# A change to a kernel

A Trainium2 kernel in raw Bass for eight cores. Each change is traced through the code before it is run; then its result is given, and at the end why.

## The inputs

From the reference program:

~~~python
kernel_name = 'mk_adaln_d1_jaxref_1024_5c5384'
~~~

The reference program's inputs, by name, type and shape, before any split over the cores:

~~~text
L0_attn_x: float32 [8, 4096, 1024]
L0_attn_W_qkv: float32 [1024, 3072]
L0_attn_b_qkv: float32 [3072]
L0_attn_ln_w: float32 [1024]
L0_attn_ln_b: float32 [1024]
L0_ffn_router_w: float32 [1024, 4]
L0_ffn_router_b: float32 [4]
L0_ffn_load_balancer: float32 [4]
L0_ffn_sw_w1: float32 [1024, 4096]
L0_ffn_sw_w3: float32 [1024, 4096]
L0_ffn_sw_w2: float32 [4096, 1024]
L0_ffn_me_eq_w: float32 [1024, 1024]
L0_ffn_me_eq_b: float32 [1024]
L0_ffn_me_wv: float32 [1024, 1024]
L0_ffn_me_bv: float32 [1024]
L0_ffn_me_wo: float32 [1024, 1024]
L0_ffn_me_bo: float32 [1024]
L0_ffn_me_c1w: float32 [1024, 2048]
L0_ffn_me_c1b: float32 [2048]
L0_ffn_me_c2w: float32 [2048, 1024]
L0_ffn_me_c2b: float32 [1024]
L0_ffn_ce_syn_w: float32 [1024, 1024]
L0_ffn_ce_syn_b: float32 [1024]
L0_ffn_ce_wv: float32 [1024, 1024]
L0_ffn_ce_bv: float32 [1024]
L0_ffn_ce_wo: float32 [1024, 1024]
L0_ffn_ce_bo: float32 [1024]
L0_ffn_ce_n1g: float32 [1024]
L0_ffn_ce_n1b: float32 [1024]
L0_ffn_ce_f1w: float32 [1024, 2048]
L0_ffn_ce_f1b: float32 [2048]
L0_ffn_ce_f2w: float32 [2048, 1024]
L0_ffn_ce_f2b: float32 [1024]
L0_ffn_ce_n2g: float32 [1024]
L0_ffn_ce_n2b: float32 [1024]
L0_ffn_ce_gen_w: float32 [1024, 1024]
L0_ffn_ce_gen_b: float32 [1024]
L0_ffn_ml_w1: float32 [1024, 4096]
L0_ffn_ml_b1: float32 [4096]
L0_ffn_ml_w2: float32 [4096, 1024]
L0_ffn_ml_b2: float32 [1024]
L0_c: float32 [8, 1024]
L0_wmod: float32 [1024, 6144]
~~~

## The kernel

This version passes the check below. Parts that the changes do not touch are left out, as marked.

~~~python
import contextlib
import itertools
import numpy as np
import ml_dtypes
import concourse.bass as bass
import concourse.mybir as mybir
from concourse.bass_utils import run_bass_kernel_spmd
F32 = mybir.dt.float32
BF16 = mybir.dt.bfloat16
AF = mybir.ActivationFunctionType
ALU = mybir.AluOpType
B, T, D = 8, 4096, 1024
NQ = 4
TQ = T // NQ
FC = D // 128
EPS = 1e-5
SCALE = 1.0 / 512.0
RINV = 1.0 / 1024.0
# ... lines 19 to 22 left out
V_BQ, V_BK, V_BV = 16, 17, 18
# ... lines 24 to 26 left out
DC_CAPL, DC_CBPL, DC_GA, DC_GB, DC_GW, DC_GB2 = 0, 8, 16, 24, 32, 40
NSLOT = 8
SLOT = 2048
STEPS = 48
class Counts:
    def __init__(self):
        self.now = {}
        self.value = {}
        self.counting = True
    def sig(self, sem, key=None, by=1):
        self.now[sem] = self.now.get(sem, 0) + by
        if key is not None:
            self.value[sem, key] = self.now[sem]
        return by
    def at(self, sem, key):
        return self.value.get((sem, key), 1) if self.counting else self.value[sem, key]
    def rewind(self):
        self.now = {}
        self.counting = False
class Nothing:
    def _same(self, *a, **k):
        return self
    wait_ge = then_inc = matmul = transpose = activation = dma_start = _same
# ... lines 50 to 56 stand in the diff
def build_nc():
    nc = bass.Bass("TRN2", target_bir_lowering=False)
    din = {}
    def dt_in(name, shape, dtype=F32):
        din[name] = nc.dram_tensor(name, shape, dtype, kind="ExternalInput").ap()
        return din[name]
    x_in = dt_in("x_fm", [D, T])
    c_in = dt_in("c_fm", [128, FC])
    for nm, n in SLOTS.items():
        dt_in(nm, [n, 128, SLOT])
    for nm in WHOLE:
        dt_in(nm, [128, 8192])
    router_in = dt_in("router", [128, 32])
    rb_in = dt_in("rb", [1, 4])
    lb_in = dt_in("lb", [1, 4])
    vecs_in = dt_in("vecs_fm", [128, 27, 8])
    bvrow_in = dt_in("bvrow", [1, D])
    ones_in = dt_in("ones_bf", [128, 128], BF16)
    ident_in = dt_in("ident", [128, 128])
    mask_in = dt_in("mask", [128, 384])
    hot_in = dt_in("hot", [4, 512], BF16)
    fused_sc = {nm: nc.dram_tensor(nm + "_sc", [n, 128, SLOT], BF16, kind="Internal").ap()
                for nm, n in FUSED.items()}
    x1_sc = nc.dram_tensor("x1_sc", [8, 128, 4096], F32, kind="Internal").ap()
    h2_sc = nc.dram_tensor("h2_sc", [8, 128, 4096], BF16, kind="Internal").ap()
# ... lines 82 to 85 left out
    with es:
# ... lines 87 to 103 left out
        vecs = sbt("vecs_s", [128, 27, 8])
        modc = sbt("modc", [128, 48])
        dcols = sbt("dcols", [128, 48])
        gsign = sbt("gsign", [128, 4, 8])
        ones = sbt("ones_s", [128, 128], BF16)
        sums = sbt("sums", [128, 128], BF16)
        ident = sbt("ident_s", [128, 128])
        identb = sbt("identb", [128, 128], BF16)
        mask = sbt("mask_s", [128, 384])
        hot = sbt("hot_s", [4, 512], BF16)
        w4 = sbt("w4", [4, 1024], BF16)
        routw = sbt("routw", [128, 8, 4], BF16)
# ... lines 116 to 122 left out
        epsc = sbt("epsc", [128, 1])
        cfm = sbt("cfm", [128, FC])
        silc = sbt("silc", [128, FC], BF16)
        bhl = sbt("bhl", [128, 8, 8, 2], BF16)
        bcol = sbt("bcol", [128, 8, 8])
        wkb = sbt("wkb", [128, 8], BF16)
# ... lines 129 to 135 stand in the diff
        S = {n: es.enter_context(nc.semaphore(n)) for n in names}
        C = Counts()
        acc = accs[:, :].rearrange("p (fc t) -> p fc t", t=1024)
        hbuf = hbufs[:, :].rearrange("p (fc t) -> p fc t", t=1024)
        u = us[:, :].rearrange("p (k t) -> p k t", t=1024)
        xh = xzs[:, :].rearrange("p (fc t) -> p fc t", t=512)
        z = xzs[:, :].bitcast(BF16).rearrange("p (fc t) -> p fc t", t=1024)
        acc16 = accs[:, :].bitcast(BF16)
        rrow, rrbf = wq[0:1, 0:8], stmp[0:1, 0, 0:8]
        bvrow, bvrbf = gtmp[0:1, :, :], grow[0:1, 0, :]
# ... lines 146 to 149 left out
        kT, synL, mwo = matrix(acc16[:, 0:8192]), matrix(acc16[:, 8192:16384]), matrix(acc16[:, 8192:16384])
        cwv, e1t = matrix(us[:, 0:8192]), matrix(us[:, 0:8192])
        f1t, e2t = matrix(us[:, 8192:16384]), matrix(us[:, 8192:16384])
        mwv = matrix(hbufs[:, :])
        whole = {"kT": kT, "cwv": cwv, "synL": synL, "mwv": mwv, "mwo": mwo}
        image = {"m0": images(hbufs[:, :], 4), "m2": images(acc16[:, 0:8192], 4),
                 "m1": images(acc16[:, 0:16384], 8)}
        ckc, b2c, t1c, t1m, t2m, bqk = [bcol[:, i, :] for i in range(6)]
        c0c = bcol[:, 6, 0:1]
        BHL = {"bk": 0, "bq": 1, "bqk": 2, "bs": 3, "t1c": 4, "be": 5, "t1m": 6, "t2m": 7}
        def half(n):
            return slice(n * 512, (n + 1) * 512)
        loads, ringpos = [], {}
        bank_of = {}
# ... lines 164 to 184 left out
        def tensor(t):
            turn = {"F": 0, "A": 0}
            frees = {}
            def claim(i, key):
                bank_of[key] = i
# ... lines 190 to 192 left out
                return P[i]
            def take(kind, key, evac):
                i = turn[kind] % 4 if kind == "F" else 4 + turn[kind] % 2
                turn[kind] += 1
                p = claim(i, key)
                frees[i] = (evac, key)
                return p
            def weights(key, n):
                if C.counting:
                    ringpos[key] = sum(1 for k in loads if k[1] not in WHOLE)
                    loads.append(key)
                t.wait_ge(wsem(key), wcount(key))
# ... lines 205 to 213 stand in the diff
                    m = t.matmul(p[:, cols], lhs(k), rhs(k), start=k == 0, stop=k == n - 1)
                m.then_inc(S["mm"], C.sig("mm", key))
            def stat(key, fc, mean_rhs, sq_rhs, bm, bq):
                if fc == 0:
                    claim(bm, key + ("mean",))
                    claim(bq, key + ("meansq",))
                t.matmul(P[bm][:], sums[:], mean_rhs, start=fc == 0, stop=fc == 7)
                t.matmul(P[bq][:], sums[:], sq_rhs, start=fc == 0, stop=fc == 7).then_inc(
                    S["mm"], C.sig("mm", key + ("stat", fc)))
            def attention(hh):
                held = {}
                for s in range(STEPS):
# ... lines 226 to 233 left out
                    if 13 <= s <= 16:
# ... lines 235 to 255 left out
                        if s == 16:
                            key = (hh, "keyb")
                            t.wait_ge(S["dve"], C.at("dve", "wkb16"))
# ... lines 259 to 306 left out
            def modulation(first, last):
                for mc in range(first, last):
                    if mc % 2 == 0:
                        w = weights((0, "wmod", mc // 2), 256)
                    key = ("mod", mc)
                    off = (mc % 2) * 128
                    group(take("F", key, "dve"), lambda k: w[:, k, off:off + 128],
# ... lines 314 to 330 stand in the diff
                            for c in range(4):
                                mt = t.matmul(p[:, c * 128:(c + 1) * 128],
# ... lines 333 to 346 stand in the diff
            def column(key, tiles, src, nout):
                t.wait_ge(S["dve"], C.at("dve", ("hl", src)))
                p = take("F", key, "dve")
                for m in range(nout):
                    lw = tiles(m)
                    for k in range(8):
                        mt = t.matmul(p[:, 2 * m:2 * m + 2], lw[k], bhl[:, BHL[src], k, :],
                                      start=k == 0, stop=k == 7)
# ... lines 355 to 404 stand in the diff
                if q + 1 < NQ:
                    work = itertools.chain(attention(2 * q + 2), attention(2 * q + 3))
                def router(k):
                    if k == 1:
                        key = (q, "logits")
                        p = take("F", key, "dve")
                        t.wait_ge(S["routw"], 16)
                        for t8 in range(8):
                            for kc in range(8):
                                m = t.matmul(p[:, t8 * 4:(t8 + 1) * 4],
                                             hbuf[:, kc, t8 * 128:(t8 + 1) * 128], routw[:, kc, :],
                                             start=kc == 0, stop=kc == 7)
                        m.then_inc(S["mm"], C.sig("mm", key))
                    if k == 12:
                        t.wait_ge(S["dve"], C.at("dve", (q, "wq", 3)))
                        for n in range(2):
                            key = (q, "w4", n)
                            p = take("F", key, "dve")
                            for i in range(4):
                                t8 = 4 * n + i
                                m = t.transpose(p[0:4, i * 128:(i + 1) * 128],
                                                wq[:, t8 * 4:(t8 + 1) * 4], ident[:])
                            m.then_inc(S["mm"], C.sig("mm", key))
                    if 14 <= k <= 21:
                        e, n = (k - 14) // 2, k % 2
                        key = (q, "grow", e, n)
                        p = take("F", key, "act")
                        t.wait_ge(S["dve"], C.at("dve", (q, "w4", n)))
                        t.matmul(p[:], hot[:, e * 128:(e + 1) * 128], w4[:, half(n)], start=True,
                                 stop=True).then_inc(S["mm"], C.sig("mm", key))
                def e0_hidden(part):
                    for c in range(16):
                        if c % 2 == 0:
                            i = part * 8 + c // 2
# ... lines 439 to 444 stand in the diff
                                      lambda k: hbuf[:, k, half(n)], key)
                            if c % 2 == 1 and n == 1:
                                release((q, "w1", i))
                                release((q, "w3", i))
                            if part == 0:
                                router(2 * c + n)
                            next(work, None)
                def out_stage(nm, part, last_hidden):
                    for fc in range(8):
                        w = weights((q, nm, part * 8 + fc), 128)
                        for n in range(2):
                            key = (q, nm, part, fc, n)
                            p = take("F", key, "dve")
                            for k in range(16):
                                if fc == 0 and k in (0, 8, 14, 15):
                                    sem, hid = last_hidden
                                    c = {0: 7, 8: 13, 14: 14, 15: 15}[k]
                                    t.wait_ge(S[sem], C.at(sem, (q, hid, part, c, n)))
# ... lines 463 to 468 left out
                def project(nm, nchunks, rhs, evac, first, between):
                    for c in range(nchunks):
# ... lines 471 to 473 left out
                        for n in range(2):
                            key = (q, nm, first // 8, c, n)
                            group(take("F", key, evac), lambda k: w[:, k, off:off + 128],
                                  lambda k: rhs[:, k, half(n)], key)
# ... lines 478 to 480 left out
                def norm_stat(nm, fc):
                    for n in range(2):
                        sem = "act" if nm == "n2" else "dve"
                        t.wait_ge(S[sem], C.at(sem, (q, nm, "sq", fc, n)))
                        bm, bq = (6, 7) if n == 0 else (4, 5)
                        stat((q, nm, n), fc, z[:, fc, half(n)], sq[:, (2 * fc + n) % 4, :], bm, bq)
# ... lines 487 to 493 stand in the diff
                for left in work:
                    pass
                def stats_behind(nm):
                    def between(c):
                        if c:
# ... lines 499 to 507 left out
                project("m2", 8, hbuf, "act", 0, stats_behind("n1"))
                project("m1", 16, hbuf, "act", 0, last_stat("n1"))
# ... lines 510 to 535 left out
        def scalar(s):
            def sig(key):
                return C.sig("act", key)
# ... lines 539 to 545 left out
            def attention(hh):
                for st in range(STEPS):
                    if st <= 3:
                        s.wait_ge(S[f"xload{st}"], 16 * (hh + 1))
# ... lines 550 to 554 left out
                    if st == 5:
                        s.wait_ge(S["mm"], C.at("mm", (hh, "ln1", "stat", 7)))
                        s.activation(var[:, 0, :], P[6][:], AF.Square).then_inc(
# ... lines 558 to 560 left out
                    if 9 <= st <= 12:
                        if st == 9 and hh:
                            s.wait_ge(S["h2st"], 16 * hh)
                        for fc in (2 * st - 18, 2 * st - 17):
                            s.wait_ge(S["dve"], C.at("dve", (hh, "ln1", "mul", fc)))
                            s.activation(hA[:, fc, :], xb[:, fc % 4, :], AF.Identity,
                                         bias=modc[:, fc:fc + 1],
                                         scale=dcols[:, DC_CAPL + fc:DC_CAPL + fc + 1]).then_inc(
                                S["act"], sig((hh, "h1", fc)))
                    if 13 <= st <= 16:
                        if st == 13 and hh == 0:
                            s.wait_ge(S["dve"], C.at("dve", ("ck", 1)))
                        for i in (2 * st - 26, 2 * st - 25):
                            s.wait_ge(S["mm"], C.at("mm", (hh, "k", i)))
                            for first, cnt, slot in segments(hh):
                                s.activation(kring[:, slot:slot + cnt, i, :],
# ... lines 577 to 579 left out
                                             AF.Identity, bias=ckc[:, i:i + 1]).then_inc(
                                    S["act"], sig((hh, "k", i)))
                    if 20 <= st <= 23:
                        for dc in (2 * st - 40, 2 * st - 39):
                            s.wait_ge(S["mm"], C.at("mm", (hh, "o", dc)))
                            s.activation(hA[:, dc, :], P[bank_of[hh, "o", dc]][:], AF.Copy).then_inc(
                                S["act"], sig((hh, "o", dc)))
                    if st == 26:
                        s.wait_ge(S["mm"], C.at("mm", (hh, "lna", "stat", 7)))
                        s.activation(var[:, 0, :], P[6][:], AF.Square).then_inc(
                            S["act"], sig((hh, "lna", "msq")))
                        s.activation(meanb[:, 0, :], P[6][:], AF.Copy).then_inc(
# ... lines 592 to 603 left out
                    if st == 39:
                        s.wait_ge(S["mm"], C.at("mm", (hh, "ln2", "stat", 7)))
                        s.activation(var[:, 0, :], P[6][:], AF.Square).then_inc(
                            S["act"], sig((hh, "ln2", "msq")))
                    if st == 41:
                        rstd_of((hh, "ln2"), 0)
                    if 43 <= st <= 46:
                        for fc in (2 * st - 86, 2 * st - 85):
                            s.wait_ge(S["dve"], C.at("dve", (hh, "ln2", "mul", fc)))
                            s.activation(hA[:, fc, :], xb[:, fc % 4, :], AF.Identity,
                                         bias=modc[:, 24 + fc:25 + fc],
# ... lines 615 to 622 stand in the diff
                        p = P[bank_of[key]][:]
                        if image_of is None:
                            out = image[nm][:, 2 * j:2 * j + 2, m, :]
                            p = p.rearrange("p (i n) -> p i n", n=256)
# ... lines 627 to 658 stand in the diff
                S["act"], sig(("gate", 1)))
            def ffn(q):
                work = iter(())
                if q + 1 < NQ:
                    work = itertools.chain(attention(2 * q + 2), attention(2 * q + 3))
                def router(k):
# ... lines 665 to 668 left out
                    if 14 <= k <= 21:
# ... lines 670 to 674 left out
                        s.activation(grow[:, e, half(n)], P[bank_of[key]][:], AF.Copy).then_inc(
                            S["act"], sig(key))
                def evac(key, out, func, bias):
                    s.wait_ge(S["mm"], C.at("mm", key))
                    s.activation(out, P[bank_of[key]][:], func, bias=bias).then_inc(
# ... lines 680 to 690 left out
                for part in range(2):
                    for c in range(16):
                        for n in range(2):
# ... lines 694 to 699 left out
                            s.activation(stmp[:, i % 4, :], P[bank_of[key]][:], AF.Silu).then_inc(
# ... lines 701 to 708 left out
                if q + 1 < NQ:
                    s.wait_ge(S["x1st"], 16 * (2 * q + 4))
# ... lines 711 to 738 left out
        def vector(v):
            def done(key):
                v.wait_ge(S["dve"], C.at("dve", key))
            def sig(key):
                return C.sig("dve", key)
            def attention(hh):
# ... lines 745 to 756 left out
                def variance(nm, after):
                    v.wait_ge(S["act"], C.at("act", (hh, nm, after)))
                    v.tensor_tensor(var[:, 0, :], P[7][:], var[:, 0, :], ALU.subtract).then_inc(
                        S["dve"], sig((hh, nm, "var")))
                for s in range(STEPS):
# ... lines 762 to 774 left out
                    if 13 <= s <= 16:
                        for i in (2 * s - 26, 2 * s - 25):
                            dv, tt = i // 4, i % 4
                            v.wait_ge(S["mm"], C.at("mm", (hh, "v", i)))
                            v.tensor_add(vring[:, ring6(hh, tt), half(dv)],
                                         P[bank_of[hh, "v", i]][:], bvrows[:, half(dv)]).then_inc(
                                S["dve"], sig((hh, "v", i)))
                    if s == 16:
                        v.wait_ge(S["mm"], C.at("mm", (hh, "keyb")))
                        for first, cnt, slot in segments(hh):
                            v.tensor_scalar(keyb[:, slot:slot + cnt],
                                            P[bank_of[hh, "keyb"]][:, first:first + cnt], c0c, None,
                                            ALU.add).then_inc(S["dve"], sig((hh, "keyb")))
                    if 17 <= s <= 19:
                        done((hh, "keyb"))
                        for j in (2 * s - 34, 2 * s - 33):
# ... lines 791 to 796 left out
                            v.scalar_tensor_tensor(sT[:, S_AT[j]:S_AT[j] + n],
                                                   P[bank_of[hh, "s", j]][:, 0:n],
                                                   keyb[:, slot:slot + 1], mask[:, o:o + n],
                                                   ALU.add, ALU.mult).then_inc(
# ... lines 801 to 810 left out
                    if 29 <= s <= 36:
# ... lines 812 to 820 left out
                        v.scalar_tensor_tensor(tmp, tmp, dcols[:, DC_GW + fc:DC_GW + fc + 1],
                                               rstd[:, 0, :], ALU.mult, ALU.mult).then_inc(
                            S["dve"], sig((hh, "x1 mul", fc)))
                        done((hh, "x1 mul", fc))
                        v.scalar_tensor_tensor(xh[:, fc, :], tmp,
                                               dcols[:, DC_GB2 + fc:DC_GB2 + fc + 1], xh[:, fc, :],
                                               ALU.add, ALU.add).then_inc(
# ... lines 828 to 833 left out
            def high_low(nm, src):
                hl = bhl[:, BHL[nm]]
                v.tensor_copy(hl[:, :, 0], src).then_inc(S["dve"], sig(("high", nm)))
                done(("high", nm))
                v.tensor_tensor(hl[:, :, 1], src, hl[:, :, 0], ALU.subtract).then_inc(
                    S["dve"], sig(("hl", nm)))
            def column(key, out, first, nout):
                v.wait_ge(S["mm"], C.at("mm", key))
                ps = P[bank_of[key]]
                if first is None:
                    v.tensor_copy(out, ps[:, 0:2 * nout:2]).then_inc(S["dve"], sig((key, "high")))
                else:
                    v.tensor_tensor(out, ps[:, 0:2 * nout:2], first, ALU.add).then_inc(
                        S["dve"], sig((key, "high")))
                done((key, "high"))
                v.tensor_tensor(out, ps[:, 1:2 * nout:2], out, ALU.add).then_inc(S["dve"], sig(key))
            def modulation(first, last):
                for mc in range(first, last):
                    v.wait_ge(S["mm"], C.at("mm", ("mod", mc)))
                    v.tensor_copy(modc[:, mc:mc + 1], P[bank_of["mod", mc]][:, 0:1]).then_inc(
                        S["dve"], sig(("mod", mc)))
                done(("mod", last - 1))
            def gate_column(gi, src0, dst):
                sgn, mag = gsign[:, 2 * gi, :], gsign[:, 2 * gi + 1, :]
                v.tensor_single_scalar(sgn, modc[:, src0:src0 + 8], 0.0, ALU.is_ge).then_inc(
                    S["dve"], sig(("ge", gi)))
                done(("ge", gi))
                v.tensor_scalar(sgn, sgn, 2.0, 1.0, ALU.mult, ALU.subtract).then_inc(
                    S["dve"], sig(("sgn", gi)))
                v.wait_ge(S["act"], C.at("act", ("gate", gi)))
                v.tensor_scalar_max(mag, mag, 0.25).then_inc(S["dve"], sig(("mag", gi)))
# ... lines 865 to 909 stand in the diff
                         vecs[:, V_LNW, :]).then_inc(S["dve"], sig("gw"))
# ... lines 911 to 944 stand in the diff
            gate_column(1, 40, DC_GB)
            def ffn(q):
                work = iter(())
                if q + 1 < NQ:
                    work = itertools.chain(attention(2 * q + 2), attention(2 * q + 3))
                waiting = []
                turn = {"gate": 0}
                def add_waiting():
                    key, g, fc, n = waiting.pop()
                    done(key)
                    v.scalar_tensor_tensor(acc[:, fc, half(n)], gtmp[:, g, :],
                                           dcols[:, DC_GB + fc:DC_GB + fc + 1], acc[:, fc, half(n)],
                                           ALU.mult, ALU.add).then_inc(
# ... lines 958 to 960 left out
                def gate(key, e, bias):
# ... lines 962 to 964 left out
                    if turn["gate"] == 0:
                        v.wait_ge(S["x1load"], 32 * (q + 1))
# ... lines 967 to 970 left out
                    if bias is None:
                        v.tensor_mul(gtmp[:, g, :], P[bank_of[key]][:], grow[:, e, half(n)]).then_inc(
                            S["dve"], sig(key))
                    else:
                        v.scalar_tensor_tensor(gtmp[:, g, :], P[bank_of[key]][:],
                                               vecs[:, bias, fc:fc + 1], grow[:, e, half(n)],
                                               ALU.add, ALU.mult).then_inc(S["dve"], sig(key))
# ... lines 978 to 980 left out
                    waiting.append((key, g, fc, n))
# ... lines 982 to 998 left out
                def router(k):
                    if k == 2:
                        v.wait_ge(S["mm"], C.at("mm", (q, "logits")))
                        for e in range(4):
                            v.tensor_scalar(lw(e), P[bank_of[q, "logits"]][:, e:32:4],
                                            rbl[:, e:e + 1], None, ALU.add).then_inc(
# ... lines 1005 to 1039 left out
                    if k == 13:
                        for n in range(2):
                            v.wait_ge(S["mm"], C.at("mm", (q, "w4", n)))
                            v.tensor_copy(w4[:, half(n)], P[bank_of[q, "w4", n]][0:4, :]).then_inc(
                                S["dve"], sig((q, "w4", n)))
                def norm(nm, c, g, b):
# ... lines 1046 to 1059 left out
                    if 4 <= c <= 11:
# ... lines 1061 to 1066 left out
                        for n in range(2):
                            done((q, nm, "mul", fc, n))
                            v.tensor_scalar(z[:, fc, half(n)], xb[:, (2 * fc + n) % 4, :],
                                            vecs[:, g, fc:fc + 1], vecs[:, b, fc:fc + 1],
                                            ALU.mult, ALU.add).then_inc(
                                S["dve"], sig((q, nm, "out", fc, n)))
                for part in range(2):
                    for c in range(16):
                        for n in range(2):
                            i = 2 * c + n
                            v.wait_ge(S["act"], C.at("act", (q, "u1", part, c, n)))
                            v.wait_ge(S["mm"], C.at("mm", (q, "u3", part, c, n)))
                            key = (q, "u", part, c, n)
                            v.tensor_mul(u[:, c, half(n)], stmp[:, i % 4, :],
                                         P[bank_of[q, "u3", part, c, n]][:]).then_inc(
# ... lines 1082 to 1089 left out
                for fc in range(8):
                    for n in range(2):
                        v.wait_ge(S["act"], C.at("act", (q, "m2", 0, fc, n)))
                        if fc >= 2:
                            v.wait_ge(S["mm"], C.at("mm", (q, "n1", n, "stat", fc - 2)))
                        v.tensor_mul(sq[:, (2 * fc + n) % 4, :], z[:, fc, half(n)],
                                     z[:, fc, half(n)]).then_inc(
# ... lines 1097 to 1100 left out
                for fc in range(8):
                    for n in range(2):
                        key = (q, "f2", 0, fc, n)
                        v.wait_ge(S["mm"], C.at("mm", key))
                        v.scalar_tensor_tensor(z[:, fc, half(n)], P[bank_of[key]][:],
                                               vecs[:, V_F2B, fc:fc + 1], z[:, fc, half(n)],
                                               ALU.add, ALU.add).then_inc(S["dve"], sig(key))
# ... lines 1108 to 1117 left out
        def gpsimd(g):
            g.dma_start(out=routw[:, :, :].rearrange("p k e -> p (k e)"), in_=router_in[:]).then_inc(
                S["routw"], 16)
            for key in loads:
                q, nm, j = key
                if nm in WHOLE:
                    if nm == "mwv":
                        g.wait_ge(S["m0st"], 16)
                    if nm == "mwo":
                        g.wait_ge(S["mm"], C.at("mm", ("m2", 1, 7)))
# ... lines 1128 to 1133 left out
                if nm in FUSED:
                    g.wait_ge(S[nm + "st"], 16)
                src = fused_sc[nm] if nm in FUSED else din[nm]
                o = (i % NSLOT) * SLOT
                g.dma_start(out=wring[:, o:o + SLOT], in_=src[j]).then_inc(
                    S[f"wslot{i % NSLOT}"], 16)
        def sync(y):
# ... lines 1141 to 1145 left out
            def attended(hh):
                y.wait_ge(S["dve"], C.at("dve", (hh, "x1", 7)))
                y.dma_start(out=x1_sc[hh], in_=xzs[:, :]).then_inc(S["x1st"], 16)
                if hh == 1 or hh % 2 == 0:
                    y.wait_ge(S["x1st"], 16 * (hh + 1))
                    for i in range(4):
                        y.wait_ge(S["dve"], C.at("dve", (hh, "ln2", "sub", 2 * i + 1)))
                        load_x(hh + 1, i)
# ... lines 1154 to 1180 stand in the diff
                if q + 1 < NQ:
                    attended(2 * q + 2)
                    attended(2 * q + 3)
                if q + 2 < NQ:
                    y.wait_ge(S["mm"], C.at("mm", (q, "gen", 0, 7, 1)))
                    for i in range(4):
# ... lines 1187 to 1193 stand in the diff
                                in_=acc[:, fc, :]).then_inc(S["ystore"], 16)
                y.wait_ge(S["ystore"], 128 * (q + 1))
                if q + 1 < NQ:
                    load_x1(q + 1)
        for program in (tensor, scalar, vector, gpsimd, sync):
            program(Nothing())
# ... lines 1200 to 1208 left out
def _columns(w, kc, n):
    w = np.asarray(w)
    r, c = w.shape
    b = w.reshape(r // (kc * 128), kc, 128, c // n, n).transpose(3, 0, 2, 1, 4)
    return np.ascontiguousarray(b).reshape(-1, 128, kc * n)
# ... lines 1214 to 1217 left out
def _host_inputs(inputs):
# ... lines 1219 to 1231 left out
    vecs = np.stack([np.asarray(r, dtype=np.float32) for r in vec_rows])
    vecs_fm = np.ascontiguousarray(vecs.reshape(27, 8, 128).transpose(2, 0, 1))
    p = np.arange(128)[:, None]
    i = np.arange(128)[None, :]
    mask = np.concatenate([i >= p, np.ones((128, 128), bool), i < p], axis=1)
    hot = np.zeros((4, 512), dtype=ml_dtypes.bfloat16)
    for e in range(4):
        hot[e, e * 128:(e + 1) * 128] = 1
    def whole(w):
        return _columns(w, 8, 1024)[0]
    shared = dict(
# ... lines 1243 to 1249 stand in the diff
        w1=_columns(f["sw_w1"], 8, 256), w3=_columns(f["sw_w3"], 8, 256), w2=_outputs(f["sw_w2"]),
        c2=_outputs(f["me_c2w"]), f1=_columns(f["ce_f1w"], 8, 256), f2=_outputs(f["ce_f2w"]),
        gen=_columns(f["ce_gen_w"], 8, 256), ml1=_columns(f["ml_w1"], 8, 256),
        ml2=_outputs(f["ml_w2"]), router=_columns(f["router_w"], 8, 4)[0],
        rb=f["router_b"].reshape(1, 4), lb=f["load_balancer"].reshape(1, 4),
        vecs_fm=vecs_fm, bvrow=np.ascontiguousarray(bqkv[2048:3072]).reshape(1, 1024),
        ones_bf=np.ones((128, 128), dtype=ml_dtypes.bfloat16),
        ident=np.eye(128, dtype=np.float32),
        mask=np.ascontiguousarray(mask.astype(np.float32) * np.float32(SCALE)), hot=hot,
    )
    in_maps = []
    for b in range(B):
        m = dict(shared)
        m["x_fm"] = np.ascontiguousarray(np.asarray(x[b]).T)
        m["c_fm"] = np.ascontiguousarray(np.asarray(c[b]).reshape(8, 128).T)
        in_maps.append(m)
# ... lines 1266 to 1274 left out
~~~

## The check

Each version is built for the chip and then run in the instruction-level simulator with its race detector on. The run must end, and the outputs must be finite and agree with the reference within bounds. A version can fail by a data race, a semaphore race, a deadlock, NaN or inf, wrong values, a read of memory that it has not written, or a refusal by the build. The simulator fills memory that was never written with NaN and refuses most reads of bytes that still belong to an earlier tile. The race detector takes semaphore waits and drains, with what follows from them, as order. Queue order serves between TensorE's matmuls and transposes, except in the row-tile case below; on another engine it does not order a compute instruction's write after an earlier compute instruction's read, whatever the distance. It also counts as data races, when nothing orders them, two engines on one PSUM bank and 32-partition quadrant, reads included; two matmuls from different row tiles of one tiling mode into one bank and quadrant; and two Pool instructions in which different Q7 cores both read or both write the same 16 partitions, the cores being counted from each operand's start partition. A wait on an engine's compute instruction covers its earlier compute instructions. Most reads of SBUF or PSUM bytes last written under another tensor's name are refused, padding included.

## Change 1, to the kernel above

~~~diff
--- before.py
+++ after.py
@@ -50,7 +50,7 @@
     tensor_copy = tensor_tensor = tensor_mul = tensor_add = tensor_scalar = _same
     tensor_scalar_add = tensor_scalar_max = tensor_single_scalar = _same
     scalar_tensor_tensor = reciprocal = memset = _same
-SLOTS = {"wmod": 24, "qT": 4, "synT": 4, "cwo": 4, "eqT": 4, "c1": 8, "wv": 4, "w1": 16, "w3": 16,
+SLOTS = {"wmod": 24, "qT": 4, "cwo": 4, "eqT": 4, "c1": 8, "wv": 4, "w1": 16, "w3": 16,
          "w2": 16, "c2": 8, "f1": 8, "f2": 8, "gen": 4, "ml1": 16, "ml2": 16}
 FUSED = {"m0": 4, "m1": 8, "m2": 4}
 WHOLE = ("kT", "cwv", "synL", "mwv", "mwo")
@@ -129,7 +129,7 @@
         b1c = sbt("b1c", [128, 16])
         keyb = sbt("keyb", [128, 6])
         P = [es.enter_context(nc.psum_tensor(f"p{i}", [128, 512], F32)) for i in range(8)]
-        names = ["mm", "act", "dve", "const", "ystore", "x1load", "h2load", "x1st", "h2st", "routw"]
+        names = ["mm", "act", "dve", "const", "ystore", "x1load", "h2load0", "h2load1", "x1st", "h2st", "routw"]
         names += [f"xload{i}" for i in range(4)]
         names += [nm + "st" for nm in FUSED] + [nm + "ld" for nm in WHOLE]
         names += [f"wslot{i}" for i in range(NSLOT)]
@@ -205,9 +205,11 @@
                 return wview(key, n)
             def release(key):
                 C.value["mm", ("slot", ringpos[key])] = C.now["mm"]
+            def ahead(nm):
+                if C.counting and (0, nm, 0) not in loads:
+                    loads.append((0, nm, 0))
             def whole_weight(nm):
-                if C.counting:
-                    loads.append((0, nm, 0))
+                ahead(nm)
                 t.wait_ge(S[nm + "ld"], 16)
             def group(p, lhs, rhs, key, n=8, cols=slice(0, 512)):
                 for k in range(n):
@@ -314,17 +316,17 @@
                           lambda k: silc[:, k:k + 1], key, cols=slice(0, 1))
                     if mc % 2 == 1:
                         release((0, "wmod", mc // 2))
-            def product(nm, lhs, rhs_of, nblocks, work, steps, extra=None):
-                for j in range(nblocks):
-                    if rhs_of is None:
-                        rhs = None
-                    else:
+            def product(nm, lhs, rhs_of, blocks, work, steps, extra=None):
+                count = 0
+                ringed = isinstance(rhs_of, str)
+                for j in blocks:
+                    if ringed:
                         rhs = [weights((0, rhs_of, 2 * j + kh), 512) for kh in range(2)]
                     for m in range(8):
                         key = (nm, j, m)
                         p = take("F", key, "act")
                         for k in range(8):
-                            r = e1t[:, k, half(j)] if rhs is None else rhs[k // 4][:, k % 4, :]
+                            r = rhs[k // 4][:, k % 4, :] if ringed else rhs_of[:, k, half(j)]
                             mt = t.matmul(p[:], lhs[:, k, m * 128:(m + 1) * 128], r, start=k == 0,
                                           stop=k == 7 and extra is None)
                         if extra is not None:
@@ -333,14 +335,15 @@
                                               extra[:, j * 4 + c, m * 128:(m + 1) * 128],
                                               identb[:], start=False, stop=c == 3)
                         mt.then_inc(S["mm"], C.sig("mm", key))
-                        if j * 8 + m < steps:
+                        if count < steps:
                             next(work)
-                    if rhs_of in COLUMN_OF:
+                            count += 1
+                    if ringed and rhs_of in COLUMN_OF:
                         nm_of, src = COLUMN_OF[rhs_of]
                         column((nm_of, j),
                                lambda m: [rhs[k // 4][:, k % 4, m * 128:(m + 1) * 128]
                                           for k in range(8)], src, 4)
-                    if rhs_of is not None:
+                    if ringed:
                         release((0, rhs_of, 2 * j))
                         release((0, rhs_of, 2 * j + 1))
             COLUMN_OF = {"qT": ("ck", "bk"), "cwo": ("b2", "t1c"), "c1": ("b1", "t2m")}
@@ -355,50 +358,62 @@
                 mt.then_inc(S["mm"], C.sig("mm", key))
             def of_whole(w):
                 return lambda m: [w[:, k, m * 128:(m + 1) * 128] for k in range(8)]
-            t.wait_ge(S["const"], C.at("const", "all"))
-            t.wait_ge(S["dve"], C.at("dve", "rows"))
-            p = take("F", "rb", "dve")
-            t.matmul(p[:, 0:4], ones[0:1, :], rrbf[:, 0:4], start=True, stop=False)
-            t.matmul(p[:, 0:4], ones[0:1, :], rrbf[:, 4:8], start=False, stop=True).then_inc(
-                S["mm"], C.sig("mm", "rb"))
-            for h in range(2):
-                t.matmul(take("F", ("bv", h), "dve")[:], ones[0:1, :], bvrbf[:, half(h)],
-                         start=True, stop=True).then_inc(S["mm"], C.sig("mm", ("bv", h)))
-            t.wait_ge(S["act"], C.at("act", "silc"))
-            modulation(0, 16)
+            def bias_rows():
+                t.wait_ge(S["dve"], C.at("dve", "rows"))
+                p = take("F", "rb", "dve")
+                t.matmul(p[:, 0:4], ones[0:1, :], rrbf[:, 0:4], start=True, stop=False)
+                t.matmul(p[:, 0:4], ones[0:1, :], rrbf[:, 4:8], start=False, stop=True).then_inc(
+                    S["mm"], C.sig("mm", "rb"))
+                for h in range(2):
+                    t.matmul(take("F", ("bv", h), "dve")[:], ones[0:1, :], bvrbf[:, half(h)],
+                             start=True, stop=True).then_inc(S["mm"], C.sig("mm", ("bv", h)))
+            def key_constant():
+                t.wait_ge(S["dve"], C.at("dve", ("hl", "bqk")))
+                p = take("F", "c0", "dve")
+                for k in range(8):
+                    for part in range(2):
+                        m = t.matmul(p[:, 0:1], ones[:], bhl[:, BHL["bqk"], k, part:part + 1],
+                                     start=k + part == 0, stop=k + part == 8)
+                m.then_inc(S["mm"], C.sig("mm", "c0"))
+            def run(work, steps):
+                for s in range(steps):
+                    next(work)
             a = attention(0)
             whole_weight("kT")
-            product("m0", kT, "qT", 2, a, 13)
+            product("m0", kT, "qT", range(2), a, 8)
+            t.wait_ge(S["act"], C.at("act", "silc"))
+            modulation(0, 8)
+            ahead("cwv")
+            modulation(8, 16)
+            ahead("synL")
+            run(a, 5)
             column("wkb", of_whole(kT), "bq", 8)
-            t.wait_ge(S["dve"], C.at("dve", ("hl", "bqk")))
-            p = take("F", "c0", "dve")
-            for k in range(8):
-                for part in range(2):
-                    m = t.matmul(p[:, 0:1], ones[:], bhl[:, BHL["bqk"], k, part:part + 1],
-                                 start=k + part == 0, stop=k + part == 8)
-            m.then_inc(S["mm"], C.sig("mm", "c0"))
+            key_constant()
+            bias_rows()
+            run(a, 4)
+            ahead("mwv")
             whole_weight("cwv")
-            product("f1t", cwv, "synT", 2, a, 0)
+            whole_weight("synL")
+            product("f1t", cwv, synL, range(1), a, 8)
+            modulation(16, 24)
+            product("f1t", cwv, synL, range(1, 2), a, 8)
             column("t1c", of_whole(cwv), "bs", 8)
-            modulation(16, 24)
-            for s in range(13, 17):
-                next(a)
-            whole_weight("synL")
             t.wait_ge(S["act"], C.at("act", ("f1t", 1, 7)))
-            product("m2", f1t, "cwo", 2, a, 16, synL)
+            product("m2", f1t, "cwo", range(1), a, 8, synL)
             modulation(24, 40)
+            product("m2", f1t, "cwo", range(1, 2), a, 7, synL)
+            ahead("mwo")
             whole_weight("mwv")
-            product("e1t", mwv, "eqT", 2, a, 15)
+            a = attention(1)
+            product("e1t", mwv, "eqT", range(2), a, 13)
             column("t1m", of_whole(mwv), "be", 8)
-            a = attention(1)
+            run(a, 4)
             whole_weight("mwo")
             t.wait_ge(S["act"], C.at("act", ("e1t", 1, 7)))
-            product("e2t", mwo, None, 2, a, 13)
+            product("e2t", mwo, e1t, range(2), a, 16)
             column("t2m", of_whole(mwo), "t1m", 8)
-            for s in range(13, 17):
-                next(a)
             t.wait_ge(S["act"], C.at("act", ("e2t", 1, 7)))
-            product("m1", e2t, "c1", 4, a, 31)
+            product("m1", e2t, "c1", range(4), a, 15)
             modulation(40, 48)
             def ffn(q):
                 work = iter(())
@@ -439,6 +454,8 @@
                             w1, w3 = weights((q, "w1", i), 256), weights((q, "w3", i), 256)
                         off = (c % 2) * 128
                         for n in range(2):
+                            if part == 0 and c == 0:
+                                t.wait_ge(S[f"h2load{n}"], 16 * (q + 1))
                             for nm, w, sem in (("u1", w1, "act"), ("u3", w3, "dve")):
                                 key = (q, nm, part, c, n)
                                 group(take("F", key, sem), lambda k: w[:, k, off:off + 128],
@@ -487,7 +504,6 @@
                         if fc == 7:
                             frees[bm] = ("act", (q, nm, n, "mb"))
                             frees[bq] = ("dve", (q, nm, n, "var"))
-                t.wait_ge(S["h2load"], 16 * 2 * (q + 1))
                 for part in range(2):
                     e0_hidden(part)
                     out_stage("w2", part, ("dve", "u"))
@@ -615,8 +631,9 @@
                                          scale=dcols[:, DC_CBPL + fc:DC_CBPL + fc + 1]).then_inc(
                                 S["act"], sig((hh, "h2", fc)))
                     yield
-            def product(nm, nblocks, work, steps, image_of=None):
-                for j in range(nblocks):
+            def product(nm, blocks, work, steps, image_of=None):
+                count = 0
+                for j in blocks:
                     for m in range(8):
                         key = (nm, j, m)
                         s.wait_ge(S["mm"], C.at("mm", key))
@@ -627,32 +644,41 @@
                         else:
                             out = image_of[:, m, half(j)]
                         s.activation(out, p, AF.Copy).then_inc(S["act"], sig(key))
-                        if j * 8 + m < steps:
+                        if count < steps:
                             next(work)
+                            count += 1
             def store_images(nm, n, flat):
                 s.wait_ge(S["act"], C.at("act", (nm, n // 2 - 1, 7)))
                 s.dma_start(out=fused_sc[nm].rearrange("i p n -> p i n"),
                             in_=flat.rearrange("p (i n) -> p i n", i=n)).then_inc(S[nm + "st"], 16)
+            def run(work, steps):
+                for st in range(steps):
+                    next(work)
+            for dst, src in ((vecs[:], vecs_in[:]), (cfm[:], c_in[:]), (ones[:], ones_in[:]),
+                             (ident[:], ident_in[:]), (mask[:], mask_in[:]), (hot[:], hot_in[:]),
+                             (rrow[:, 0:4], rb_in[:]), (rrow[:, 4:8], lb_in[:]),
+                             (bvrow, bvrow_in.rearrange("o (a b) -> o a b", a=2))):
+                s.dma_start(out=dst, in_=src).then_inc(S["const"], C.sig("const", "all", 16))
             s.wait_ge(S["const"], C.at("const", "all"))
             s.activation(silc[:], cfm[:], AF.Silu).then_inc(S["act"], sig("silc"))
             a = attention(0)
-            product("m0", 2, a, 13)
+            product("m0", range(2), a, 8)
             store_images("m0", 4, hbufs[:, :])
-            product("f1t", 2, a, 0, f1t)
+            run(a, 9)
+            product("f1t", range(1), a, 8, f1t)
             s.wait_ge(S["dve"], C.at("dve", ("mod", 23)))
             s.activation(gsign[:, 1, :], modc[:, 16:24], AF.Abs).then_inc(
                 S["act"], sig(("gate", 0)))
-            for st in range(13, 17):
-                next(a)
-            product("m2", 2, a, 16)
+            product("f1t", range(1, 2), a, 8, f1t)
+            product("m2", range(1), a, 8)
+            product("m2", range(1, 2), a, 7)
             store_images("m2", 4, acc16[:, 0:8192])
-            product("e1t", 2, a, 15, e1t)
             a = attention(1)
-            product("e2t", 2, a, 13, e2t)
-            for st in range(13, 17):
-                next(a)
+            product("e1t", range(2), a, 13, e1t)
+            run(a, 4)
+            product("e2t", range(2), a, 16, e2t)
             s.wait_ge(S["m2st"], 16)
-            product("m1", 4, a, 31)
+            product("m1", range(4), a, 15)
             store_images("m1", 8, acc16[:, 0:16384])
             s.wait_ge(S["dve"], C.at("dve", ("mod", 47)))
             s.activation(gsign[:, 3, :], modc[:, 40:48], AF.Abs).then_inc(
@@ -865,45 +891,46 @@
                 done(("mag", gi))
                 v.tensor_mul(dcols[:, dst:dst + 8], sgn, mag).then_inc(S["dve"], sig(("clip", gi)))
                 done(("clip", gi))
+            def run(work, steps):
+                for s in range(steps):
+                    next(work)
             v.memset(epsc[:], EPS).then_inc(S["dve"], sig("eps"))
             v.wait_ge(S["const"], C.at("const", "all"))
+            v.tensor_scalar(sums[:], ones[:], RINV, None, ALU.mult).then_inc(S["dve"], sig("sums"))
+            high_low("bk", vecs[:, V_BK, :])
+            high_low("bq", vecs[:, V_BQ, :])
+            a = attention(0)
+            run(a, 8)
+            for j in range(2):
+                column(("ck", j), ckc[:, 4 * j:4 * j + 4], None, 4)
+            v.tensor_mul(bqk, vecs[:, V_BQ, :], vecs[:, V_BK, :]).then_inc(S["dve"], sig("bqk"))
             v.tensor_copy(rrbf, rrow).then_inc(S["dve"], sig("rrbf"))
             v.tensor_copy(bvrbf.rearrange("o (a b) -> o a b", a=2), bvrow).then_inc(
                 S["dve"], sig("rows"))
-            v.tensor_scalar(sums[:], ones[:], RINV, None, ALU.mult).then_inc(S["dve"], sig("sums"))
             v.tensor_copy(identb[:], ident[:]).then_inc(S["dve"], sig("identb"))
-            v.tensor_mul(bqk, vecs[:, V_BQ, :], vecs[:, V_BK, :]).then_inc(S["dve"], sig("bqk"))
-            high_low("bk", vecs[:, V_BK, :])
-            high_low("bq", vecs[:, V_BQ, :])
             done("bqk")
             high_low("bqk", bqk)
             high_low("bs", vecs[:, V_SYNB, :])
             high_low("be", vecs[:, V_EQB, :])
+            modulation(0, 16)
+            v.tensor_scalar_add(dcols[:, DC_CAPL:DC_CAPL + 8], modc[:, 8:16], 1.0).then_inc(
+                S["dve"], sig("ca"))
+            done("ca")
+            run(a, 5)
+            column("wkb", bcol[:, 7, :], None, 8)
+            done("wkb")
+            v.tensor_copy(wkb[:], bcol[:, 7, :]).then_inc(S["dve"], sig("wkb16"))
+            v.wait_ge(S["mm"], C.at("mm", "c0"))
+            v.tensor_copy(c0c, P[bank_of["c0"]][:, 0:1]).then_inc(S["dve"], sig("c0"))
             v.wait_ge(S["mm"], C.at("mm", "rb"))
             v.tensor_copy(rbl[:], P[bank_of["rb"]][:, 0:4]).then_inc(S["dve"], sig("rb"))
             for h in range(2):
                 v.wait_ge(S["mm"], C.at("mm", ("bv", h)))
                 v.tensor_copy(bvrows[:, half(h)], P[bank_of["bv", h]][:]).then_inc(
                     S["dve"], sig(("bv", h)))
-            modulation(0, 16)
-            v.tensor_scalar_add(dcols[:, DC_CAPL:DC_CAPL + 8], modc[:, 8:16], 1.0).then_inc(
-                S["dve"], sig("ca"))
-            done("ca")
-            a = attention(0)
-            for s in range(8):
-                next(a)
-            column(("ck", 0), ckc[:, 0:4], None, 4)
-            for s in range(8, 13):
-                next(a)
-            column(("ck", 1), ckc[:, 4:8], None, 4)
-            column("wkb", bcol[:, 7, :], None, 8)
-            done("wkb")
-            v.tensor_copy(wkb[:], bcol[:, 7, :]).then_inc(S["dve"], sig("wkb16"))
-            v.wait_ge(S["mm"], C.at("mm", "c0"))
-            v.tensor_copy(c0c, P[bank_of["c0"]][:, 0:1]).then_inc(S["dve"], sig("c0"))
-            column("t1c", t1c, vecs[:, V_CEBV, :], 8)
-            done("t1c")
-            high_low("t1c", t1c)
+            done(("bv", 1))
+            run(a, 4)
+            run(a, 8)
             modulation(16, 24)
             gate_column(0, 16, DC_GA)
             v.tensor_mul(dcols[:, DC_GW:DC_GW + 8], dcols[:, DC_GA:DC_GA + 8],
@@ -911,34 +938,32 @@
             v.tensor_mul(dcols[:, DC_GB2:DC_GB2 + 8], dcols[:, DC_GA:DC_GA + 8],
                          vecs[:, V_LNB, :]).then_inc(S["dve"], sig("gates"))
             done("gates")
-            for s in range(13, 17):
-                next(a)
-            for j in range(2):
-                for s in range(8):
-                    next(a)
-                column(("b2", j), b2c[:, 4 * j:4 * j + 4], vecs[:, V_CEBO, 4 * j:4 * j + 4], 4)
-            done(("b2", 1))
-            v.tensor_tensor(b2c, b2c, vecs[:, V_SYNB, :], ALU.add).then_inc(S["dve"], sig("b2 all"))
+            run(a, 8)
+            column("t1c", t1c, vecs[:, V_CEBV, :], 8)
+            done("t1c")
+            high_low("t1c", t1c)
+            run(a, 8)
+            column(("b2", 0), b2c[:, 0:4], vecs[:, V_CEBO, 0:4], 4)
             modulation(24, 40)
             v.tensor_scalar_add(dcols[:, DC_CBPL:DC_CBPL + 8], modc[:, 32:40], 1.0).then_inc(
                 S["dve"], sig("cb"))
             done("cb")
-            for s in range(33, STEPS):
-                next(a)
+            run(a, 7)
+            column(("b2", 1), b2c[:, 4:8], vecs[:, V_CEBO, 4:8], 4)
+            done(("b2", 1))
+            v.tensor_tensor(b2c, b2c, vecs[:, V_SYNB, :], ALU.add).then_inc(S["dve"], sig("b2 all"))
+            a = attention(1)
+            run(a, 13)
             column("t1m", t1m, vecs[:, V_MEBV, :], 8)
             done("t1m")
             high_low("t1m", t1m)
-            a = attention(1)
-            for s in range(13):
-                next(a)
+            run(a, 4)
+            run(a, 16)
             column("t2m", t2m, vecs[:, V_MEBO, :], 8)
             done("t2m")
             high_low("t2m", t2m)
-            for s in range(13, 17):
-                next(a)
             for j in range(4):
-                for s in range(8 if j < 3 else 7):
-                    next(a)
+                run(a, (8, 7, 0, 0)[j])
                 column(("b1", j), b1c[:, 4 * j:4 * j + 4],
                        vecs[:, V_C1B0 + j // 2, 4 * (j % 2):4 * (j % 2) + 4], 4)
             modulation(40, 48)
@@ -1154,27 +1179,22 @@
                 y.wait_ge(S["act"], C.at("act", (hh, "h2", 7)))
                 y.dma_start(out=h2_sc[hh], in_=hA[:, :, :].rearrange("p k t -> p (k t)")).then_inc(
                     S["h2st"], 16)
-            def load_h2(q):
-                y.wait_ge(S["h2st"], 16 * (2 * q + 2))
-                for n in range(2):
-                    y.dma_start(out=hbuf[:, :, half(n)], in_=h2_sc[2 * q + n].rearrange(
-                        "p (k t) -> p k t", t=512)).then_inc(S["h2load"], 16)
+            def load_h2(q, n):
+                y.wait_ge(S["h2st"], 16 * (2 * q + n + 1))
+                y.dma_start(out=hbuf[:, :, half(n)], in_=h2_sc[2 * q + n].rearrange(
+                    "p (k t) -> p k t", t=512)).then_inc(S[f"h2load{n}"], 16)
             def load_x1(q):
                 y.wait_ge(S["x1st"], 16 * (2 * q + 2))
                 for n in range(2):
                     y.dma_start(out=acc[:, :, half(n)], in_=x1_sc[2 * q + n].rearrange(
                         "p (k t) -> p k t", t=512)).then_inc(S["x1load"], 16)
-            for dst, src in ((vecs[:], vecs_in[:]), (ones[:], ones_in[:]), (ident[:], ident_in[:]),
-                             (mask[:], mask_in[:]), (hot[:], hot_in[:]), (cfm[:], c_in[:]),
-                             (rrow[:, 0:4], rb_in[:]), (rrow[:, 4:8], lb_in[:]),
-                             (bvrow, bvrow_in.rearrange("o (a b) -> o a b", a=2))):
-                y.dma_start(out=dst, in_=src).then_inc(S["const"], C.sig("const", "all", 16))
             for i in range(4):
                 load_x(0, i)
             attended(0)
+            y.wait_ge(S["mm"], C.at("mm", "t1m"))
+            load_h2(0, 0)
             attended(1)
-            y.wait_ge(S["mm"], C.at("mm", "t1m"))
-            load_h2(0)
+            load_h2(0, 1)
             y.wait_ge(S["m1st"], 16)
             load_x1(0)
             for q in range(NQ):
@@ -1187,7 +1207,8 @@
                         load_x(2 * q + 4, i)
                 if q + 1 < NQ:
                     y.wait_ge(S["mm"], C.at("mm", (q, "ml1", 1, 15, 1)))
-                    load_h2(q + 1)
+                    for n in range(2):
+                        load_h2(q + 1, n)
                 for fc in range(8):
                     y.wait_ge(S["dve"], C.at("dve", (q, "y", fc)))
                     y.dma_start(out=y_out[fc * 128:(fc + 1) * 128, q * TQ:(q + 1) * TQ],
@@ -1243,7 +1264,7 @@
         wmod=_columns(inputs["L0_wmod"], 8, 256),
         qT=_columns(wqkv[:, 0:1024].T, 4, 512), kT=whole(wqkv[:, 1024:2048].T),
         wv=_columns(wqkv[:, 2048:3072], 4, 512),
-        cwv=whole(f["ce_wv"]), synT=_columns(f["ce_syn_w"].T, 4, 512),
+        cwv=whole(f["ce_wv"]),
         synL=whole(f["ce_syn_w"].T), cwo=_columns(f["ce_wo"], 4, 512),
         mwv=whole(f["me_wv"]), eqT=_columns(f["me_eq_w"].T, 4, 512), mwo=whole(f["me_wo"]),
         c1=_columns(f["me_c1w"], 4, 512),
~~~

### Trace

1. Hunks in order:
- `SLOTS` loses "synT".
- `h2load` becomes `h2load0` and `h2load1`.
- `ahead(nm)` puts a whole-matrix load in `loads` early.
- Tensor `product` takes an iterable `blocks`, a string or matrix `rhs_of`, and its own `count`.
- Tensor setup is reordered. The `const` wait goes, m0 runs before modulation, f1t uses `synL` as its right side, and m2 and f1t are split around modulation.
- `e0_hidden` waits on `h2load{n}` at part 0, c 0; the old joint wait goes.
- Scalar gets the nine constant DMAs and the new step split.
- Vector is reordered to match.
- Sync loses the constants and splits `load_h2(q, n)`.
- The host drops synT.

2. Values of f1t. The old `synT=_columns(f["ce_syn_w"].T, 4, 512)` and `synL=whole(f["ce_syn_w"].T)` hold the same matrix. Block j, k of the old ring is columns 512j to 512j+511 of row chunk k, which is `synL[:, k, half(j)]`. Results agree, and nothing printed still names synT.

3. Step totals. Each generator yields 48 times.
- Attention 0, tensor: 8 (m0) + 5 + 4 + 8 + 8 (f1t) + 8 + 7 (m2) = 48. Scalar: 8 + 9 + 8 + 8 + 8 + 7 = 48. Vector: 8 + 5 + 4 + 8 + 8 + 8 + 7 = 48.
- Attention 1, tensor and scalar: 13 + 4 + 16 + 15 = 48. Vector: 13 + 4 + 16 + 8 + 7 = 48.
- `count` restarts per call and j keeps its true value, so keys such as ("f1t", 1, 7) still exist.

4. Deadlock among the three compute streams.
- Tensor m0 block 0 carries steps 0 to 7, then column ("ck",0). Vector runs 8 steps, then ck 0 and ck 1. The `("hl","bk")` it needs precedes those steps.
- Tensor then does mod 0-15, steps 8-12, wkb, c0, rb, bv0, bv1, steps 13-16. Vector drains in the same order. `rows` and `("hl","bqk")` come before modulation on vector, so `bias_rows` and `key_constant` are not ahead of their producers.
- F banks rotate over four. A fifth take waits for a dve or act key that the other engine reaches without needing that take: bv1, for instance, reuses wkb's bank, and vector drains wkb first.
- After f1t block 0, scalar waits ("mod",23). Tensor issues mod 16-23 there. Vector gets there after steps 17-24, and `gate_column(0)` waits on scalar's gate 0, which follows. No cycle.
- b2 block 0 needs `("hl","t1c")`; vector makes it before steps 33-40. Mod 24-39 and `cb` come before vector steps 41-47, and the h2 scaling is at steps 43-46.
- Columns t1m, t2m and b1 line up in the same way.

5. Does anything read a constant before it exists, now that tensor has no `const` wait? `ones` in `bias_rows` and `key_constant` sits behind dve waits, and vector waited `const` at 144 first. `identb` in m2 sits behind column t1c's wait on `("hl","bs")`, issued after `identb`. `sums` is read by the step 1-4 statistics, and the wait in front of them is in lines left out. `sums` is vector's first operation after `const`, before every attention operation, so any dve wait there covers it. The printed lines show no read without such a wait. Scalar issues all nine DMAs before its own wait for the full 144, so that wait cannot pass on a partial count.

6. Staging rows. `bvrow` is gtmp, `rrow` is wq, `rrbf` is stmp and `bvrbf` is grow; their copies now follow steps 0-7. Could attention overwrite them? Attention of later halves runs inside `ffn`, which uses these four buffers, so attention works elsewhere. Closed by `attention(2 * q + 2)` in ffn.

7. Overlays of whole matrices.
- kT is in acc16 low; its last read is column wkb, ahead of the first m2 matmul, and the m2 image writes there wait on that matmul.
- synL is in acc16 high from early on, where nothing was before. mwo overwrites it after `C.at("mm", ("m2", 1, 7))`, the last read of synL.
- cwv is in us low, read through f1t and column t1c; e1t is written only after e1t matmuls, later on TensorE.
- f1t is overwritten by e2t, whose matmuls follow m2.
- mwv goes to hbufs after `m0st`.
- m1 images cover mwo after column t2m, and scalar waits `m2st`.

8. The Pool queue is in order, so can an early load block a needed one? mwv waits `m0st`; the m0 ring loads of steps 13-16 listed before it presumably need that too (`if nm in FUSED`). `m0st` needs only m0, whose loads are first. mwo is listed after all m2 loads, and its wait needs only work fed by earlier entries. `ahead` prevents a duplicate entry, and `ringpos` skips WHOLE names. No cycle.

9. `load_h2(0, 0)` now precedes `attended(1)`. It waits mm t1m, the last read of mwv, and `h2st` at 16. Sync is held there until t1m, which is after steps 0-12 of attention 1. Their x loads were issued in `attended(0)` (hh % 2 == 0), and the first x1 store of half 1 belongs to steps 29-36. Nothing needed for t1m is behind the wait.

10. Is `load_h2(q+1, 0)` a semaphore race? It waits `h2st` at 16·(2q+3), while the store of half 2q+3 may already be issued; the DMA page of the Trainium skill warns that two DMAs in flight on one semaphore can fill each other's count. Test: scalar at st 9 of half 2q+3 does `s.wait_ge(S["h2st"], 16 * hh)`, that is 16·(2q+3), before it writes hA. Sync issues that half's store only after act `(hh, "h2", 7)`. The earlier store had therefore finished before the later one started, and the wait is met only by the right increments.

11. Readers of hbuf in ffn. Group n waits `h2load{n}` at 16·(q+1) before its first matmul. Router k=1 reads all eight t8 blocks, but it is called after c=0, n=1, when both waits have passed. The next increments come after mm `(q,"ml1",1,15,1)`, later than both waits on TensorE, so each count is unambiguous.

12. Same-engine hazards on vector. `c0c` is the scalar operand of the step 16 keyb operation; the new `done(("bv", 1))` comes after c0 and covers it along with bvrows. `wkb` copies after `done("wkb")`. dcols columns are behind `done("ca")`, `done("gates")` and `done("cb")`. Scalar's bias reads of modc follow waits on dve multiplications issued after those, and its Abs reads follow the waits on ("mod", 23) and ("mod", 47). No gap found.

13. Weighing: no fault was found in the printed lines. The riskiest new access is the half load of hbuf from `h2_sc`, closed by scalar's `h2st` wait at st 9 and by the mm t1m wait. The remaining doubt is the unseen wait in front of the first use of `sums`. The forecast is a pass.

Verdict before the run: it passes the check (chance of passing: 83 in 100).

### Result

The version passed the check. It also gave the right result on a Trainium2 chip.

## Why change 1 passed

A near version deadlocked:

~~~text
DeadlockException: Deadlock detected!
simulate(): machine quiescent with 5 timeline(s) still parked — deadlock:
  Core 0: PE waits for PL, PL waits for PE.
  Core 0: PE is stuck at I-1435 (EventSemaphore, just before kernel.py:330): wslot2 (Sem125) is 64 and must be >= 80. PL I-33025 (DMACopy, kernel.py:1163) would add 16, but comes 3 instructions after I-33022, where PL is stuck; 69 more instructions would add to it.
  Core 0: PL is stuck at I-33022 (EventSemaphore, just before kernel.py:1153): mm (Sem100) is 142 and must be >= 150. PE I-1449 (Matmult, kernel.py:334) would add 1, but comes 14 instructions after I-1435, where PE is stuck; 2179 more instructions would add to it.
[cut]
~~~

From that version to this one:

~~~diff
--- before.py
+++ after.py
@@ -402,6 +402,6 @@
             product("m2", f1t, "cwo", range(1), a, 8, synL)
             modulation(24, 40)
+            product("m2", f1t, "cwo", range(1, 2), a, 7, synL)
             ahead("mwo")
-            product("m2", f1t, "cwo", range(1, 2), a, 7, synL)
             whole_weight("mwv")
             a = attention(1)
~~~

Pool issues the entries of `loads` in the order in which TensorE's program lists them, and before "mwo" it stops at `g.wait_ge(S["mm"], C.at("mm", ("m2", 1, 7)))`. That wait protects `synL`, which shares acc16's upper half with `mwo` and is last read by m2 block 1. So the order needed is that every "cwo" ring load precedes "mwo" in the list. Here `ahead("mwo")` stands after `product("m2", f1t, "cwo", range(1, 2), a, 7, synL)`, whose `weights` calls list cwo 2 and 3 first.

The near version differs only in that order: there `ahead("mwo")` came before block 1. Its message shows the cycle. Pool is parked on mm at 142, needing 150; the gap of eight equals block 1's eight groups. TensorE is parked on `wslot2` at 64, needing 80, and the Pool DMA that would add 16 comes three instructions after the parked wait. The message names no weight, but by the hunk headers kernel.py:330 and 334 are the two matmul lines of `product`, and line 334 runs only with `extra`, which only the m2 calls pass. The parked wait is therefore the one that `weights` places for block 1's ring loads, and the missing DMA is a cwo load. The deciding rule, from the code, is that one in-order Pool queue may not hold a wait ahead of the loads that satisfy it. The message confirms it, and the chip run of the passing version was right.

The trace in hindsight. Step 8 decided it: "mwo is listed after all m2 loads, and its wait needs only work fed by earlier entries" is the very order the near version broke. Recounted, the step totals are 48 on all three compute engines for both attentions, the nine constant DMAs give 144, and step 10's 16·(2q+3) matches `16 * hh` at hh = 2q+3. Step 5 rested on left-out lines for the first use of `sums`, step 6 inferred that attention avoids the staging buffers, and step 8's "presumably" guessed which loads steps 13 to 16 list. The result settles these for this build and its simulated schedule.

To carry over. When a prefetch is moved earlier in a load list served by one in-order queue, check that the wait in front of it needs no work fed by loads listed after it.
